# A change to a kernel

A Trainium2 kernel in raw Bass. Each change is traced through the code before it is run; then its result is given, and at the end why.

## The inputs

The reference program's inputs, by name, type and shape:

~~~text
x: float32 [12500, 128]
src: int32 [212500]
dst: int32 [212500]
edge_type_8: int32 [212500]
L0_gnn_W1: float32 [8, 128, 128]
L0_gnn_loop1: float32 [128, 128]
L0_gnn_b1: float32 [128]
L0_gnn_W2: float32 [8, 128, 128]
L0_gnn_loop2: float32 [128, 128]
L0_gnn_b2: float32 [128]
L1_gnn_W: float32 [128, 128]
L1_gnn_b: float32 [128]
L1_gnn_gamma: float32 [128]
L1_gnn_beta: float32 [128]
L2_gnn_W: float32 [128, 128]
L2_gnn_b: float32 [128]
L2_gnn_attn: float32 [1, 4, 64]
~~~

## The kernel

This version passes the check below. Parts that the changes do not touch are left out, as marked.

~~~python
import concourse.bass as bass
from concourse import mybir
from contextlib import ExitStack
F32, I32, BF16 = mybir.dt.float32, mybir.dt.int32, mybir.dt.bfloat16
ALU = mybir.AluOpType
ACT = mybir.ActivationFunctionType
AX = mybir.AxisListType
P = 128
N, D, E, R = 12500, 128, 212500, 8
HEADS, HD = 4, 32
NB = -(-N // P)
LAST = N - (NB - 1) * P
ET = -(-E // P)
# ... lines 14 to 16 left out
K = 8
RING = 4
MAX_STEPS = ET + NB - 1
NG = -(-MAX_STEPS // (K * RING)) * RING
NS = NG * K
SC = -(-NS // P)
SW = SC * P
RW = D + HEADS
ROWS = NB * P
EROWS = ET * P
LN_EPS = BN_EPS = 1e-5
SLOPE = 0.2
# ... lines 29 to 34 stand in the diff
        self.eng, self.sem, self.n, self.at = eng, sem, 0, 0
    def inc(self, ins):
        ins.then_inc(self.sem, 1)
        self.n += 1
        return ins
    def hold(self):
        self.eng.wait_ge(self.sem, self.at + self.n)
    def step(self, ins):
        self.inc(ins)
        self.hold()
# ... lines 45 to 50 left out
def build_gnn(nc, x, src, dst, etype, W1, loop1, b1, W2, loop2, b2, lw, lb, gamma, beta, gw, gb, attn, out):
    ctx = ExitStack()
    sb = lambda name, shape, dt=F32: ctx.enter_context(nc.sbuf_tensor(name, shape, dt))
    sem = lambda name: ctx.enter_context(nc.semaphore(name))
    dram = lambda name, shape, dt=F32: nc.dram_tensor(name, shape, dt, kind="Internal").ap()
    with ctx:
        X = sb("X", [P, NB, D])
        ACC = sb("ACC", [P, NB, RW])
        IDXA = sb("IDXA", [P, SW], I32)
        DLOA = sb("DLOA", [P, SW])
        DSTA = sb("DSTA", [P, SW])
# ... lines 62 to 70 stand in the diff
        WT = sb("WT", [P, (R + 1) * D])
        BIAS = sb("BIAS", [P, RW + HEADS])
        IOTA = sb("IOTA", [P, P])
        PCOL = sb("PCOL", [P, 1])
        IDENT = sb("IDENT", [P, P])
# ... lines 76 to 82 left out
        RSTD, NMR = sb("RSTD", [P, NB]), sb("NMR", [P, NB])
        SCR = sb("SCR", [P, 4, 4 * P])
        HB, HT = sb("HB", [P, 2, D]), sb("HT", [P, 2, D])
        SM = sb("SM", [P, 6, K * HEADS])
        SI = sb("SI", [P, NB, 2 * HEADS])
        MJ = sb("MJ", [P, NB, HEADS])
        PSUM = ctx.enter_context(nc.psum_tensor("PSUM", [P, 8 * 512], F32))
        PS = [PSUM[:, i * 512:(i + 1) * 512] for i in range(8)]
# ... lines 91 to 96 left out
        def bcast(ap, *shape):
            return ap.broadcast_to(list(shape))
        words = ACC[:].rearrange("p b w -> p (b w)")
        used = [0]
        def part(n):
            a = words[:, used[0]:used[0] + n]
            used[0] += n
            return a
        s_ld = [sem(f"s_ld{i}") for i in range(6)]
        s_bad, chains = sem("s_bad"), []
        s_k, s_pk, s_v = sem("s_k"), sem("s_pk"), sem("s_v")
# ... lines 108 to 114 stand in the diff
        JUNKS = [JUNK, POSA[:, 0:EC], DLOA[:, 0:EC]]
        SIGNS = [a.bitcast(BF16)[:, 0:EC] for a in (SLOB[:, 0:SW // 2], SLOB[:, SW // 2:SW], DSTA[:, 0:SW // 2])]
        SRCF = IDXA[:, 0:EC].bitcast(F32)
        assert (NB + 1) % len(JUNKS) == 0
        IOTI = G[:].rearrange("p r k w -> p (r k w)")[:, 0:SW].bitcast(I32)
# ... lines 120 to 127 left out
        SE, FL, COL, RH = cut(NB, 2), cut(NB, 2).bitcast(I32), cut(NB, 8), cut(NB, 2)
# ... lines 129 to 236 left out
        with nc.Block() as block:
# ... lines 238 to 280 left out
            def _(q):
                q.memset(X[:, NB - 1, :], 0.0).then_inc(s_v, 1)
# ... lines 283 to 288 left out
                c.inc(q.memset(MTAIL[:, D + 1:D + 2], -FAR))
                c.inc(q.memset(TAILI[:, 0:P], -1))
                c.hold()
# ... lines 292 to 297 stand in the diff
                c.inc(q.memset(BAD, 0.0))
                c.inc(q.tensor_scalar(NTHR, THR, -1.0, 0.5, ALU.mult, ALU.add))
                q.wait_ge(s_ld[1], 16)
                c.inc(q.tensor_copy(SRCF[0:EP, :], EDG[1][0:EP, :].bitcast(I32)))
# ... lines 302 to 332 left out
        with nc.Block() as block:
            @block.gpsimd
            def _(q):
                q.wait_ge(s_tix, 1)
                for col in range(SC):
                    if col >= 2:
                        q.wait_ge(s_tix, col)
                    q.indirect_dma_start(EGI[col % 2], None, ET1,
                                         bass.IndirectOffsetOnAxis(ap=TIX[:, col:col + 1], axis=0)).then_inc(s_eg, 16)
                    q.wait_ge(s_eg, 16 * (col + 1))
            @block.vector
# ... lines 344 to 350 stand in the diff
                    c.step(q.tensor_copy(SE, PS[0][0:NB, 0:2]))
                    start, end = SE[:, 0:1], SE[:, 1:2]
                    c.inc(q.tensor_copy(FL[:, 0:1], start))
                    c.inc(q.tensor_scalar(COL[:, 0:1], end, -1.0, None, ALU.add))
                    c.inc(q.tensor_tensor(COL[:, 1:2], end, start, ALU.is_gt))
                    c.hold()
                    c.step(q.tensor_copy(FL[:, 1:2], COL[:, 0:1]))
                    c.step(q.tensor_scalar(FL, FL, 7, None, ALU.arith_shift_right))
# ... lines 359 to 364 stand in the diff
                    c.step(q.tensor_copy(COL[:, 6:7], PS[1][0:NB, 0:1]))
                    c.inc(q.tensor_tensor(COL[:, 7:8], COL[:, 6:7], COL[:, 5:6], ALU.add))
                    c.inc(q.tensor_tensor(RH[:, 1:2], COL[:, 2:3], COL[:, 6:7], ALU.subtract))
                    c.inc(q.tensor_scalar(RH[:, 0:1], PCOL[0:NB, :], float(-NB), None, ALU.add))
# ... lines 369 to 375 left out
                    q.sem_inc(s_v, 1)
                    pe += 1
                    q.wait_ge(s_pe, pe)
                    bstep = SLOB[:] if s else DSTA[:]
                    for k in range(0, SW, 512):
# ... lines 381 to 400 stand in the diff
                    c.step(q.tensor_scalar(TMPW[:, 0:SC], TMPW[:, 0:SC], float(ET - 1), None, ALU.min))
                    c.step(q.tensor_copy(TIX, TMPW[:, 0:SC]))
                    q.sem_inc(s_tix, 1)
                    for col in range(SC):
# ... lines 405 to 417 left out
                        q.sem_inc(s_v, 1)
            @block.tensor
            def _(q):
                v = 2
                for s, cnt in ((0, CNTA), (1, CNTB)):
                    v += 1
                    q.wait_ge(s_v, v)
# ... lines 425 to 458 left out
        SIW, MJW = SI[:].rearrange("p b h -> p (b h)"), MJ[:].rearrange("p b h -> p (b h)")
        def wait(q, s, v):
            if not (isinstance(v, int) and v <= 0):
                q.wait_ge(s, v)
        def is_first(g):
            return isinstance(g, int) and g == 0
# ... lines 465 to 470 left out
        def words_of(q, table, at, n, top):
            if q.engine not in spare:
                spare[q.engine] = [q.alloc_register(f"word{k}") for k in range(K)]
            regs = spare[q.engine][:n]
            q.load(regs, table[0:1, bass.ds(at, n)])
            return [q.snap(r, min_val=0, max_val=top) for r in regs]
        def blocks(q, breg, g):
            return words_of(q, breg, g * K, K, NB - 1)
        pool = [sem(f"work{i}") for i in range(20)]
        assert [s.num for s in pool] == list(range(pool[0].num, pool[0].num + len(pool)))
        in_use = [0]
        def own(name):
            in_use[0] += 1
            return pool[in_use[0] - 1]
# ... lines 485 to 518 left out
            def body(j):
                for u in range(2):
                    front(u, j * 2 + u)
                    if u or not is_first(j):
                        back(1 - u, j * 2 + u - 1, j - 1 + u)
# ... lines 524 to 528 left out
        def dense(tag, normed, load, width, bias_at, table, before=None, prepare=None):
# ... lines 530 to 539 left out
            with nc.Block() as block:
# ... lines 541 to 544 left out
                        def body(j):
                            for u in range(2):
                                b = j * 2 + u
                                q.wait_ge(s_ea, b + 1)
                                q.wait_ge(s_ev, b * 2 + 1)
                                q.dma_start(tabv[:, bass.ds(b, 1), :], stage[:, u:u + 1, :]).then_inc(s_st[u], 16)
# ... lines 551 to 559 left out
                def _(q):
                    if normed:
                        norm_scalar(q, s_var, s_std, s_norm)
                    def front(u, b):
                        wait(q, s_tr, b - 1)
                        if normed:
                            q.activation(HB[:, u, :], XW[:, bass.ds(b * D, D)], ACT.Relu,
                                         bias=NMR[:, bass.ds(b, 1)], scale=RSTD[:, bass.ds(b, 1)]).then_inc(s_h, 1)
# ... lines 568 to 601 left out
                def _(q):
# ... lines 603 to 610 left out
                    def back(u, b, j):
# ... lines 612 to 617 left out
                        q.matmul(PS[4 + 3 * u][:, 0:aw], HT[:, u, :], WT[:, bias_at:width], start=True, stop=True).then_inc(s_mm, 1)
                    overlapped(q, front, back)
        def load_relations(W, wl, bias):
            def load(q, s):
                q.dma_start(WT[:, 0:R * D].rearrange("d (r h) -> d r h", r=R), W.rearrange("r d h -> d r h")).then_inc(s, 16)
                q.dma_start(WT[:, R * D:(R + 1) * D], wl).then_inc(s, 16)
                q.dma_start(BIAS[:, 0:D], bias.partition_broadcast(P)).then_inc(s, 16)
            load.total = 48
            return load
        IOTP = PS[7][:, 0:P]
        def one_hot(q, r, dlo, g, op=ALU.is_equal, iota=IOTA[:]):
            return q.tensor_tensor(OH[:, r % 2], bcast(iota.unsqueeze(1), P, K, P),
                                   bcast(dlo[:, bass.ds(g * K, K)].unsqueeze(2), P, K, P), op)
        def slot(k):
            return PS[k // 2][:, (k % 2) * 256:(k % 2) * 256 + RW]
        def groups(q, body):
            def ring(j):
# ... lines 635 to 640 stand in the diff
                wait(q, s_add, g * K + h * K // 2 + k)
                a = acc_of(regs[k], w)
                q.tensor_tensor(a, a, slot(h * 4 + k)[:, 0:w], ALU.add).then_inc(s_add, 1)
        def gather(q, r, table, row, s_got):
            for k in range(K):
                q.indirect_dma_start(G[:, r, k, 0:row], None, table,
                                     bass.IndirectOffsetOnAxis(ap=IDS[:, r, k:k + 1], axis=0)).then_inc(s_got[r], 16)
        def sum_pass(tag, table, row, w, rank):
            fresh()
            s_ids, s_oh, s_mm, s_add = own(tag + "ids"), own(tag + "oh"), own(tag + "mm"), own(tag + "add")
            s_got = [sem(tag + f"got{r}") for r in range(RING)]
# ... lines 652 to 655 left out
            with nc.Block() as block:
                @block.scalar
                def _(q):
                    def body(j, r, g):
                        wait(q, s_mm, 2 * (g - RING + 1))
                        q.copy(IDS[:, r, :], IDXA[:, bass.ds(g * K, K)]).then_inc(s_ids, 1)
# ... lines 662 to 664 left out
                    def body(j, r, g):
                        wait(q, s_ids, g + 1)
                        q.nop(nofuse=True)
                        gather(q, r, table, row, s_got)
                    groups(q, body)
                @block.vector
                def _(q):
# ... lines 672 to 701 left out
                    def body(j, r, g):
                        wait(q, s_mm, 2 * (g - 1))
                        one_hot(q, r, DLOA, g, iota=IOTP).then_inc(s_oh, 1)
                        if not rank:
                            regs = blocks(q, BREGA, g)
# ... lines 707 to 721 left out
                    def ring(j):
                        for r in range(RING):
                            body(j, r, j * RING + r)
# ... lines 725 to 755 left out
        def scatter_pass(tag):
# ... lines 757 to 759 left out
            with nc.Block() as block:
                @block.scalar
                def _(q):
                    def body(j, r, g):
                        wait(q, s_sc[r], 16 * K * j)
                        q.copy(IDS[:, r, :], POSA[:, bass.ds(g * K, K)]).then_inc(s_ids, 1)
                        for h in range(2):
                            q.wait_ge(s_tr, 2 * g + h + 1)
                            wait(q, s_mm, 2 * g + h - 1)
                            q.copy(SCR[:, h, :], PS[4 + h][:]).then_inc(s_ot, 1)
# ... lines 770 to 776 left out
                    def body(j, r, g):
                        wait(q, s_tr, 2 * (g - 1))
                        one_hot(q, r, DLOA, g, iota=IOTP).then_inc(s_oh, 1)
                        wait(q, s_sc[r], 16 * K * j)
                        srci = SM[:, r, 0:K].bitcast(I32)
                        q.tensor_scalar(srci, IDXA[:, bass.ds(g * K, K)], 3, None, ALU.arith_shift_right).then_inc(s_x, 1)
                        q.tensor_copy(G[:, r, :, D + 2], DSTA[:, bass.ds(g * K, K)]).then_inc(s_x, 1)
                        q.wait_ge(s_x, 3 * g + 2)
                        q.tensor_copy(G[:, r, :, D + 1], srci).then_inc(s_x, 1)
                        for h in range(2):
                            q.wait_ge(s_mm, 2 * g + h + 1)
                            for n in range(2):
                                q.tensor_copy(G[:, r, h * 4 + 2 * n:h * 4 + 2 * n + 2, 0:D],
                                              PS[2 * h + n][:].rearrange("p (s w) -> p s w", s=2)[:, :, 0:D]).then_inc(s_cp, 1)
                    groups(q, body)
                @block.tensor
                def _(q):
                    def body(j, r, g):
                        regs = blocks(q, BREGA, g)
# ... lines 796 to 801 left out
                        for h in range(2):
# ... lines 803 to 807 left out
                            m.then_inc(s_mm, 1)
                    groups(q, body)
                @block.gpsimd
                def _(q):
                    def body(j, r, g):
                        q.wait_ge(s_ids, g + 1)
                        q.wait_ge(s_x, 3 * g + 3)
                        q.wait_ge(s_cp, 4 * g + 4)
                        q.nop(nofuse=True)
                        for k in range(K):
                            q.indirect_dma_start(MSG, bass.IndirectOffsetOnAxis(ap=IDS[:, r, k:k + 1], axis=0), G[:, r, k, :], None,
                                                 bounds_check=E - 1, oob_is_err=False).then_inc(s_sc[r], 16)
                    groups(q, body)
                    for s in s_sc:
                        q.wait_ge(s, 16 * K * (NG // RING))
        def message_pass(tag, w):
            fresh()
            s_oh, s_mm, s_add, s_c, s_z = (own(tag + n) for n in ("oh", "mm", "add", "c", "z"))
            s_got = [own(tag + f"got{r}") for r in range(RING)]
            tiles = MSG.rearrange("(t p) w -> t p w", p=P)
            with nc.Block() as block:
                def load(q, parity):
                    def body(j, r, g):
# ... lines 831 to 837 stand in the diff
                    groups(q, body)
                @block.sync
# ... lines 840 to 845 left out
                def _(q):
                    def body(j, r, g):
                        q.wait_ge(s_got[r], 16 * K * (j + 1))
                        q.nop(nofuse=True)
                        at = bass.ds(g * K, K)
                        q.tensor_copy(IDXB[:, at], G[:, r, :, D + 2]).then_inc(s_c, 1)
                        q.tensor_tensor(SLOB[:, at], G[:, r, :, D + 1], SLOB[:, at], ALU.subtract).then_inc(s_c, 1)
                    groups(q, body)
                @block.vector
# ... lines 855 to 885 stand in the diff
                wait(q, s_use, n - 1)
                q.dma_start(STG[n % 2], HROWV[:, n * CH:(n + 1) * CH, 0:D]).then_inc(s_row[n % 2], 16)
        def batch_norm_stage(tag):
            fresh()
            s_row, s_use, s_p, s_c, s_m, s_sq, s_pe, s_g = ([own(tag + "row0"), own(tag + "row1")], own(tag + "use"), own(tag + "p"),
# ... lines 891 to 903 left out
            with nc.Block() as block:
# ... lines 905 to 947 left out
                def _(q):
# ... lines 949 to 951 left out
                            q.wait_ge(s_use, NCH + n - 1)
                        q.activation(STG[n % 2], ACC[:, n * CH:(n + 1) * CH, 0:D], ACT.Square).then_inc(s_sq, 1)
# ... lines 954 to 964 stand in the diff
                    def body(j, r, g):
                        q.wait_ge(s_got[r], 16 * K * (j + 1))
                        q.dma_start(keep[:, bass.ds(g, 1), :], G[:, r, :, :].rearrange("p k w -> p (k w)").unsqueeze(1)).then_inc(s_st[r], 16)
                    groups(q, body)
                    for s in s_st:
                        q.wait_ge(s, 16 * (NG // RING))
                @block.gpsimd
                def _(q):
# ... lines 973 to 979 stand in the diff
                @block.scalar
# ... lines 981 to 1020 stand in the diff
                        for k in (2 * n, 2 * n + 1):
                            wait(q, s_mx, g * K + k)
                            a = MJW[:, bass.ds(regs[k] * HEADS, HEADS)]
# ... lines 1024 to 1054 stand in the diff
                def _(q):
                    c = Chain(q, s_c)
# ... lines 1057 to 1089 stand in the diff
                        q.wait_ge(s_ex, g + 1)
                        q.nop(nofuse=True)
                        rows = G[:, r, :, 0:D].rearrange("p k (h f) -> p k h f", h=HEADS)
                        q.tensor_tensor(rows, rows, bcast(G[:, r, :, D:RW].unsqueeze(3), P, K, HEADS, HD), ALU.mult).then_inc(s_wt, 1)
# ... lines 1094 to 1138 stand in the diff
        sum_pass("g1", TAB, D, D, False)
        def load_square(W, bias, more=None):
            def load(q, s):
                q.dma_start(WT[:, 0:D], W).then_inc(s, 16)
                q.dma_start(BIAS[:, 0:D], bias.partition_broadcast(P)).then_inc(s, 16)
# ... lines 1144 to 1167 left out
        s_row, s_use, s_c, s_var, s_std, s_norm, s_h, s_o = ([own("f_row0"), own("f_row1")], own("f_use"), own("f_c"), own("f_var"), own("f_std"),
                                                             own("f_norm"), own("f_h"), own("f_o"))
        with nc.Block() as block:
# ... lines 1171 to 1197 left out
            def _(q):
                norm_scalar(q, s_var, s_std, s_norm)
                with q.Fori(0, NB) as b:
                    q.activation(words[:, bass.ds(b * RW, D)], XW[:, bass.ds(b * D, D)], ACT.Relu,
                                 bias=NMR[:, bass.ds(b, 1)], scale=RSTD[:, bass.ds(b, 1)]).then_inc(s_h, 1)
        with nc.Block() as block:
            s_z = own("f_z")
# ... lines 1205 to 1209 left out
        s_c, s_f, s_o = own("e_c"), own("e_f"), own("e_o")
# ... lines 1211 to 1242 left out
~~~

## The check

Each version is built for the chip and then run in the instruction-level simulator with its race detector on. The run must end, and the outputs must be finite and agree with the reference within bounds. A version can fail by a data race, a semaphore race, a deadlock, NaN or inf, wrong values, a read of memory that it has not written, or a refusal by the build. The simulator fills memory that was never written with NaN and refuses most reads of bytes that still belong to an earlier tile.

## Change 1, to the kernel above

~~~diff
--- before.py
+++ after.py
@@ -29,6 +29,7 @@
 BIG = 1e30
 FAR = float(1 << 20)
 CH = 14
+WIN = 9
 NCH = NB // CH
 class Chain:
     def __init__(self, eng, sem):
@@ -62,9 +63,11 @@
         POSA = sb("POSA", [P, SW])
         IDXB = DSTA[:].bitcast(I32)
         SLOB = sb("SLOB", [P, SW])
-        BREGA = sb("BREGA", [1, SW], I32)
-        BREGB = sb("BREGB", [1, SW], I32)
-        TREGB = sb("TREGB", [1, SW], I32)
+        REGS = sb("REGS", [P, SW], I32)
+        BREGA, BREGB, TREGB, WOFFB = (REGS[i * 32:i * 32 + 1, :] for i in range(4))
+        GB = sb("GB", [1, NG], I32)
+        ZERO = sb("ZERO", [P, 512], BF16)
+        IDENTB = sb("IDENTB", [P, P], BF16)
         G = sb("G", [P, RING, K, RW])
         OH = sb("OH", [P, 2, K, P])
         IDS = sb("IDS", [P, RING, K], I32)
@@ -108,7 +111,7 @@
         s_pe, s_eg, s_tix = sem("s_pe"), sem("s_eg"), sem("s_tix")
         EDG = [part(EC), part(EC)]
         EDF = part(EC)
-        SELX, ITER, TMPW = part(SW), part(SW), part(SW)
+        SELX, ITER, TMPW, GBF = part(SW), part(SW), part(SW), part(NG)
         EGI = [part(3 * P).bitcast(I32) for _ in range(2)]
         EGF = part(3 * P)
         JUNK = OH[:].rearrange("p a k n -> p (a k n)")[:, 0:EC]
@@ -292,6 +295,8 @@
                 q.sem_inc(s_v, 1)
                 q.wait_ge(s_pk, 10)
                 c.inc(q.tensor_scalar(IDENT[:], IOTA[:], PCOL[:], None, ALU.is_equal))
+                c.inc(q.tensor_scalar(IDENTB[:], IOTA[:], PCOL[:], None, ALU.is_equal))
+                c.inc(q.memset(ZERO[:], 0.0))
                 c.inc(q.tensor_scalar(UST[:], IOTA[:], PCOL[:], None, ALU.is_gt))
                 c.inc(q.tensor_scalar(USTB[:], IOTA[:], PCOL[:], None, ALU.is_gt))
                 c.inc(q.tensor_scalar(LINB[:], IOTA[:], PCOL[:], None, ALU.is_le))
@@ -344,7 +349,8 @@
             def _(q):
                 c = chains[0]
                 pe = 0
-                for s, (breg, treg) in enumerate(((BREGA, None), (BREGB, TREGB))):
+                for s, at_row in enumerate((0, 32)):
+                    row = slice(at_row, at_row + 1)
                     q.sem_inc(s_v, 1)
                     pe += 1
                     q.wait_ge(s_pe, pe)
@@ -359,6 +365,7 @@
                     c.step(q.tensor_copy(COL[:, 2:4], FL))
                     c.step(q.tensor_tensor(COL[:, 4:5], COL[:, 3:4], COL[:, 2:3], ALU.subtract))
                     c.step(q.scalar_tensor_tensor(COL[:, 5:6], COL[:, 4:5], 1.0, COL[:, 1:2], ALU.add, ALU.mult))
+                    c.step(q.tensor_scalar(COL[:, 5:6], COL[:, 5:6], 1.0, None, ALU.max))
                     q.sem_inc(s_v, 1)
                     pe += 1
                     q.wait_ge(s_pe, pe)
@@ -381,20 +388,31 @@
                         w = min(512, SW - k)
                         c.inc(q.tensor_scalar(bstep[:, k:k + w], PS[2 + k // 512][:, 0:w], float(NB), None, ALU.add))
                     c.hold()
-                    c.step(q.tensor_scalar(TMPW[0:1, :], bstep[0:1, :], float(NB - 1), None, ALU.min))
-                    c.inc(q.tensor_copy(breg[:], TMPW[0:1, :]))
+                    c.step(q.tensor_scalar(TMPW[:], bstep, float(NB - 1), None, ALU.min))
+                    c.inc(q.tensor_copy(REGS[row, :], TMPW[row, :]))
                     c.inc(q.tensor_scalar(bstep, bstep, float(P), None, ALU.mult))
                     c.hold()
                     q.sem_inc(s_v, 1)
                     pe += 1
                     q.wait_ge(s_pe, pe)
                     if s:
+                        blk = TMPW.rearrange("p (g k) -> p g k", k=K)
+                        far = SELX.rearrange("p (g k) -> p g k", k=K)
+                        c.step(q.tensor_scalar(GBF, blk[:, 0:NG, 0], float(NB - WIN), None, ALU.min))
+                        c.inc(q.tensor_copy(GB[:], GBF[0:1, :]))
+                        c.step(q.tensor_tensor(far[:, 0:NG], blk[:, 0:NG], bcast(GBF.unsqueeze(2), P, NG, K), ALU.subtract))
+                        off, far = TMPW[:, 0:NS], SELX[:, 0:NS]
+                        c.step(q.tensor_scalar(off, far, 3.0, float(512 - 3 * RW), ALU.is_ge, ALU.mult))
+                        c.step(q.scalar_tensor_tensor(off, far, float(RW), off, ALU.mult, ALU.add))
+                        c.step(q.tensor_scalar(far, far, 6.0, float(512 - 3 * RW), ALU.is_ge, ALU.mult))
+                        c.step(q.tensor_tensor(off, off, far, ALU.add))
+                        c.step(q.tensor_copy(WOFFB[:, 0:NS], off[96:97, :]))
                         for k in range(0, SW, 512):
                             w = min(512, SW - k)
-                            c.inc(q.tensor_tensor(TMPW[0:1, k:k + w], PS[2 + k // 512][0:1, 0:w], ITER[0:1, k:k + w], ALU.add))
+                            c.inc(q.tensor_tensor(TMPW[:, k:k + w], PS[2 + k // 512][:, 0:w], ITER[:, k:k + w], ALU.add))
                         c.hold()
-                        c.step(q.tensor_scalar(TMPW[0:1, :], TMPW[0:1, :], float(ET - 1), None, ALU.min))
-                        c.step(q.tensor_copy(treg[:], TMPW[0:1, :]))
+                        c.step(q.tensor_scalar(TMPW[:], TMPW[:], float(ET - 1), None, ALU.min))
+                        c.step(q.tensor_copy(TREGB, TMPW[64:65, :]))
                         continue
                     tl = PS[2][:, 0:SC]
                     c.step(q.tensor_tensor(TMPW[:, 0:SC], tl, ISTEP, ALU.add))
@@ -635,6 +653,26 @@
                 for r in range(RING):
                     body(j, r, j * RING + r)
             loop(q, NG // RING, ring)
+        def window(n):
+            return PSUM[:, n * 1536:(n + 1) * 1536]
+        def clear(q, n):
+            for i in range(3):
+                q.matmul(PS[n * 3 + i][:, 0:3 * RW], ZERO[:, 0:P], ZERO[:, 0:3 * RW], start=True, stop=False, skip_group_check=True)
+        def into_window(q, n, off, w, hot, rows):
+            return q.matmul(window(n)[:, bass.ds(off, w)], hot, rows, start=False, stop=False, skip_group_check=True)
+        def add_window(q, s_mm, s_add, n, g):
+            [base] = words_of(q, GB, g, 1, NB - WIN)
+            wait(q, s_mm, g + 1)
+            wait(q, s_add, g)
+            a = words[:, bass.ds(base * RW, WIN * RW)].rearrange("p (a c) -> p a c", a=3)
+            q.tensor_tensor(a, a, window(n).rearrange("p (a c) -> p a c", a=3)[:, :, 0:3 * RW], ALU.add).then_inc(s_add, 1)
+        def rings(q, ring):
+            ring(0)
+            with q.Fori(1, NG // RING - 1) as j:
+                ring(j)
+            ring(NG // RING - 1)
+        def there(x):
+            return not isinstance(x, int) or 0 <= x < NG
         def add_half(q, s_mm, s_add, regs, g, h, w):
             wait(q, s_mm, 2 * g + h + 1)
             for k in range(K // 2):
@@ -831,7 +869,7 @@
                         if r % 2 != parity:
                             return
                         regs = words_of(q, TREGB, g * K, K, ET - 1)
-                        wait(q, s_mm, 2 * (g - RING + 1))
+                        wait(q, s_mm, g - RING + 1)
                         wait(q, s_oh, g - RING + 1)
                         for k in range(K):
                             q.dma_start(G[:, r, k, :], tiles[bass.ds(regs[k], 1), :, :].rearrange("o p w -> p (o w)")).then_inc(s_got[r], 16)
@@ -855,31 +893,26 @@
                 def _(q):
                     q.memset(words, 0.0).then_inc(s_z, 1)
                     q.wait_ge(s_z, 1)
-                    def adds(g):
-                        regs = blocks(q, BREGB, g)
-                        for h in range(2):
-                            add_half(q, s_mm, s_add, regs[h * 4:h * 4 + 4], g, h, w)
                     def body(j, r, g):
                         q.wait_ge(s_c, 2 * g + 2)
-                        wait(q, s_mm, 2 * (g - 1))
+                        wait(q, s_mm, g - 1)
                         one_hot(q, r, SLOB, g).then_inc(s_oh, 1)
                         if not is_first(g):
-                            adds(g - 1)
-                    groups(q, body)
-                    adds(NG - 1)
+                            add_window(q, s_mm, s_add, (r + 1) % 2, g - 1)
+                    groups(q, body)
+                    add_window(q, s_mm, s_add, 1, NG - 1)
                 @block.tensor
                 def _(q):
-                    sums(q, s_got, s_oh, s_add, s_mm, w)
-        def sums(q, s_got, s_oh, s_add, s_mm, w):
-            def body(j, r, g):
-                q.wait_ge(s_got[r], 16 * K * (j + 1))
-                q.wait_ge(s_oh, g + 1)
-                for h in range(2):
-                    wait(q, s_add, (g - 1) * K + (h + 1) * K // 2)
-                    for k in range(h * 4, h * 4 + 4):
-                        m = q.matmul(slot(k)[:, 0:w], OH[:, r % 2, k, :], G[:, r, k, 0:w], start=True, stop=True)
-                    m.then_inc(s_mm, 1)
-            groups(q, body)
+                    def body(j, r, g):
+                        regs = words_of(q, WOFFB, g * K, K, 1536 - RW)
+                        wait(q, s_add, g - 1)
+                        clear(q, r % 2)
+                        q.wait_ge(s_got[r], 16 * K * (j + 1))
+                        q.wait_ge(s_oh, g + 1)
+                        for k in range(K):
+                            m = into_window(q, r % 2, regs[k], w, OH[:, r % 2, k, :], G[:, r, k, 0:w])
+                        m.then_inc(s_mm, 1)
+                    groups(q, body)
         STG = [GW[:, i * CH * D:(i + 1) * CH * D].rearrange("p (b d) -> p b d", b=CH) for i in range(2)]
         def load_rows(q, s_row, s_use):
             for n in range(NCH):
@@ -954,11 +987,23 @@
                     q.wait_ge(s_p, 1)
                     q.activation(VAR, VAR, ACT.Sqrt).then_inc(s_sq, 1)
         PAIRS = K // 2
+        READY = 9
         def largest_pass(tag):
             fresh()
-            s_ids, s_oh, s_v, s_tr, s_red, s_mx, s_c = (own(tag + n) for n in ("ids", "oh", "v", "tr", "red", "mx", "c"))
+            s_ids, s_oh, s_tn, s_nt, s_pc, s_ts, s_sj, s_step, s_red, s_mx, s_c = (own(tag + n) for n in (
+                "ids", "oh", "tn", "nt", "pc", "ts", "sj", "step", "red", "mx", "c"))
             s_got, s_st = [sem(tag + f"got{r}") for r in range(RING)], [own(tag + f"st{r}") for r in range(RING)]
             keep = KEEP.rearrange("g p w -> p g w")
+            wtb, scrb = WT[:].bitcast(BF16), SCR[:].rearrange("p a c -> p (a c)").bitcast(BF16)
+            SEL = wtb[0:3 * K, 0:K * P].rearrange("p (k n) -> p k n", k=K)
+            NEGI = wtb[:, K * P:(K + 1) * P]
+            ohb = OH[:].rearrange("p a k n -> p (a k n)").bitcast(BF16)
+            MASK = [ohb[:, i * K * P:(i + 1) * K * P].rearrange("p (k n) -> p k n", k=K) for i in range(2)]
+            TURN = [scrb[:, i * K * P:(i + 1) * K * P].rearrange("p (k e) -> p k e", k=K) for i in range(2)]
+            ROWS = [scrb[0:3 * K, (4 + i) * 512:(5 + i) * 512] for i in range(2)]
+            PIECES = [HT[:, i, :].bitcast(BF16)[:, 0:HEADS * 3 * K].rearrange("p (h q k) -> p h q k", h=HEADS, q=3) for i in range(2)]
+            REST = SM[:, 1, :].rearrange("p (h k) -> p h k", h=HEADS)
+            MASKT, ROWST = PS[4].bitcast(BF16), PS[5].bitcast(BF16)[0:3 * K, 0:512]
             with nc.Block() as block:
                 @block.sync
                 def _(q):
@@ -973,7 +1018,7 @@
                     def body(j, r, g):
                         q.wait_ge(s_ids, g + 1)
                         wait(q, s_st[r], 16 * j)
-                        wait(q, s_v, (g - RING + 1) * K)
+                        wait(q, s_pc, 4 * (g - RING + 1))
                         q.nop(nofuse=True)
                         gather(q, r, HROW, RW, s_got)
                     groups(q, body)
@@ -981,40 +1026,83 @@
                 def _(q):
                     def ids(r, g):
                         q.copy(IDS[:, r, :], IDXB[:, bass.ds(g * K, K)]).then_inc(s_ids, 1)
-                    def body(j, r, g):
-                        q.wait_ge(s_got[r], 16 * K * (j + 1))
-                        q.wait_ge(s_oh, g + 1)
-                        for k in range(K):
-                            wait(q, s_tr, g * K + k - 3)
-                            for hd in range(HEADS):
-                                m = q.activation(SCR[:, k % 4, hd * P:(hd + 1) * P], OH[:, r % 2, k, :], ACT.Identity,
-                                                 bias=G[:, r, k, D + hd:D + hd + 1], scale=-BIG)
-                            m.then_inc(s_v, 1)
+                    def masks(r, g):
+                        q.wait_ge(s_tn, g + 1)
+                        wait(q, s_step, PAIRS * (g - 1))
+                        q.copy(TURN[r % 2], MASKT.rearrange("p (k e) -> p k e", k=K)).then_inc(s_nt, 1)
+                    def body(j, r, g):
+                        masks(r + 1, g + 1)
+                        q.wait_ge(s_ts, g + 1)
+                        q.copy(ROWS[r % 2], ROWST).then_inc(s_sj, 1)
                         ids((r + 2) % RING, g + 2)
                     for g in range(2):
                         ids(g, g)
+                    masks(0, 0)
                     groups(q, body)
                 @block.tensor
                 def _(q):
-                    def body(j, r, g):
+                    q.wait_ge(s_c, READY)
+                    def masks(r, g):
+                        q.wait_ge(s_oh, g + 1)
+                        wait(q, s_nt, g)
                         for k in range(K):
-                            q.wait_ge(s_v, g * K + k + 1)
-                            wait(q, s_red, (g - 1) * PAIRS + k // 2 + 1)
-                            for hd in range(HEADS):
-                                m = q.transpose(PS[k][:, hd * P:(hd + 1) * P], SCR[:, k % 4, hd * P:(hd + 1) * P], IDENT[:])
-                            m.then_inc(s_tr, 1)
+                            m = q.transpose(MASKT[:, k * P:(k + 1) * P], MASK[r % 2][:, k, :], IDENTB[:])
+                        m.then_inc(s_tn, 1)
+                    def body(j, r, g):
+                        masks(r + 1, g + 1)
+                        q.wait_ge(s_pc, 4 * (g + 1))
+                        wait(q, s_sj, g)
+                        for hd in range(HEADS):
+                            m = q.transpose(ROWST[:, hd * P:(hd + 1) * P], PIECES[r % 2][:, hd].rearrange("p q k -> p (q k)"), IDENTB[:])
+                        m.then_inc(s_ts, 1)
+                        q.wait_ge(s_nt, g + 1)
+                        q.wait_ge(s_sj, g + 1)
+                        for n in range(PAIRS):
+                            wait(q, s_red, PAIRS * g + n - 1)
+                            for k in (2 * n, 2 * n + 1):
+                                bank = PS[k % 4]
+                                q.matmul(bank, SEL[:, k, :], ROWS[r % 2], start=True, stop=False)
+                                m = q.matmul(bank.rearrange("p (h e) -> p h e", h=HEADS), NEGI, bcast(TURN[r % 2][:, k, :].unsqueeze(1), P, HEADS, P),
+                                             start=False, stop=True)
+                            m.then_inc(s_step, 1)
+                    masks(0, 0)
                     groups(q, body)
                 @block.vector
                 def _(q):
                     c = Chain(q, s_c)
+                    c.inc(q.tensor_copy(IOTP, IOTA[:]))
                     c.inc(q.memset(MJ[:], -BIG))
-                    c.step(q.memset(words, 0.0))
+                    c.inc(q.memset(words, 0.0))
+                    c.inc(q.tensor_scalar(NEGI, IDENT[:], -BIG, None, ALU.mult))
+                    oct_i, octave, within = HB[:, 0, 0:1].bitcast(I32), HB[:, 0, 1:2], HB[:, 0, 2:3]
+                    c.step(q.tensor_copy(oct_i, PCOL[:]))
+                    c.step(q.tensor_scalar(oct_i, oct_i, 3, None, ALU.arith_shift_right))
+                    c.step(q.tensor_copy(octave, oct_i))
+                    c.step(q.scalar_tensor_tensor(within, octave, -8.0, PCOL[:], ALU.mult, ALU.add))
+                    c.step(q.tensor_scalar(SEL, bcast(IOTA[0:3 * K, 0:K].unsqueeze(2), 3 * K, K, P), within[0:3 * K, :], None, ALU.is_equal))
+                    assert c.n == READY
+                    def mask(r, g):
+                        wait(q, s_tn, g - 1)
+                        q.tensor_tensor(MASK[r % 2], bcast(IOTP.unsqueeze(1), P, K, P),
+                                        bcast(SLOB[:, bass.ds(g * K, K)].unsqueeze(2), P, K, P), ALU.not_equal).then_inc(s_oh, 1)
+                    def pieces(j, r, g):
+                        high, mid, low = (PIECES[r % 2][:, :, i, :] for i in range(3))
+                        scores = G[:, r, :, D:RW].rearrange("p k h -> p h k")
+                        q.wait_ge(s_got[r], 16 * K * (j + 1))
+                        wait(q, s_ts, g - 1)
+                        q.tensor_copy(high, scores).then_inc(s_pc, 1)
+                        q.wait_ge(s_pc, 4 * g + 1)
+                        q.tensor_tensor(REST, scores, high, ALU.subtract).then_inc(s_pc, 1)
+                        q.wait_ge(s_pc, 4 * g + 2)
+                        q.tensor_copy(mid, REST).then_inc(s_pc, 1)
+                        q.wait_ge(s_pc, 4 * g + 3)
+                        q.tensor_tensor(low, REST, mid, ALU.subtract).then_inc(s_pc, 1)
                     def reduced(n):
                         return SM[:, 0, n * 2 * HEADS:(n + 1) * 2 * HEADS]
                     def reduce(g, n):
-                        q.wait_ge(s_tr, g * K + 2 * n + 2)
+                        q.wait_ge(s_step, PAIRS * g + n + 1)
                         wait(q, s_mx, (g - 1) * K + 2 * n + 2)
-                        q.tensor_reduce(reduced(n), PSUM[:, n * 1024:(n + 1) * 1024].rearrange("p (h e) -> p h e", e=P), AX.X,
+                        q.tensor_reduce(reduced(n), PSUM[:, (n % 2) * 1024:(n % 2 + 1) * 1024].rearrange("p (h e) -> p h e", e=P), AX.X,
                                         ALU.max).then_inc(s_red, 1)
                     def largest(g, n, regs):
                         wait(q, s_red, g * PAIRS + n + 1)
@@ -1024,31 +1112,47 @@
                             q.tensor_tensor(a, a, SM[:, 0, k * HEADS:(k + 1) * HEADS], ALU.max).then_inc(s_mx, 1)
                     def body(j, r, g):
                         regs = blocks(q, BREGB, g)
-                        wait(q, s_v, K * g)
-                        one_hot(q, r + 1, SLOB, g + 1, ALU.not_equal).then_inc(s_oh, 1)
+                        mask(r + 1, g + 1)
+                        pieces(j, r, g)
                         for n in range(PAIRS):
                             reduce(g, n)
                             if n:
                                 largest(g, n - 1, regs)
                         largest(g, PAIRS - 1, regs)
-                    one_hot(q, 0, SLOB, 0, ALU.not_equal).then_inc(s_oh, 1)
+                    mask(0, 0)
                     groups(q, body)
         def attention_pass(tag):
             fresh()
             s_got = [own(tag + f"got{r}") for r in range(RING)]
-            s_c, s_oh, s_tr, s_ot, s_sc, s_z, s_ex, s_wt, s_mm, s_add = (own(tag + n) for n in ("c", "oh", "tr", "ot", "sc", "z", "ex", "wt", "mm", "add"))
+            s_c, s_oh, s_of, s_tr, s_ot, s_sc, s_z, s_ex, s_wt, s_mm, s_add = (own(tag + n) for n in (
+                "c", "oh", "of", "tr", "ot", "sc", "z", "ex", "wt", "mm", "add"))
             keep = KEEP.rearrange("g p w -> p g w")
-            hots = [a.rearrange("p (k n) -> p k n", k=K) for a in
-                    (OH[:, 0].rearrange("p k n -> p (k n)"), OH[:, 1].rearrange("p k n -> p (k n)"), POSA[:, 0:K * P], WT[:, 0:K * P])]
-            def scores_of(r):
-                return PS[6 + r % 2][:, 0:K * 2 * HEADS].rearrange("p (k h) -> p k h", k=K)
-            def z_of(r):
-                return SM[:, r % 2, :].rearrange("p (k h) -> p k h", k=K)
+            wide = 6 * HEADS
+            HOT = [a.bitcast(BF16)[:, i * K * P:(i + 1) * K * P].rearrange("p (k n) -> p k n", k=K) for a in (WT[:], POSA[:]) for i in range(2)]
+            scrb = SCR[:].rearrange("p a c -> p (a c)").bitcast(BF16)
+            TURN = [scrb[:, i * K * P:(i + 1) * K * P].rearrange("p (k e) -> p k e", k=K) for i in range(4)]
+            SIP = DSTA[:].bitcast(BF16)[:, 0:NB * wide]
+            HOTT = PS[6].bitcast(BF16)
+            def scores_of(n):
+                return PS[7][:, n * K * wide:(n + 1) * K * wide].rearrange("p (k q h) -> p k q h", k=K, q=3)
+            def sums_of(n):
+                return SM[:, 2 * n:2 * n + 2, :].rearrange("p a c -> p (a c)").rearrange("p (k h) -> p k h", k=K)
+            def z_of(n):
+                return SM[:, 4 + n, :].rearrange("p (k h) -> p k h", k=K)
+            def behind(j, r, d):
+                return j * RING + r + d, (r + d) % RING, j + (r + d) // RING
+            def schedule(q, early, body):
+                for i in range(-early, 0):
+                    body(0, i)
+                def ring(j):
+                    for r in range(RING):
+                        body(j, r)
+                rings(q, ring)
             with nc.Block() as block:
                 @block.sync
                 def _(q):
                     def body(j, r, g):
-                        wait(q, s_mm, 2 * (g - RING + 1))
+                        wait(q, s_mm, g - RING + 1)
                         q.dma_start(G[:, r, :, :].rearrange("p k w -> p (k w)").unsqueeze(1), keep[:, bass.ds(g, 1), :]).then_inc(s_got[r], 16)
                     groups(q, body)
                 @block.vector
@@ -1057,33 +1161,47 @@
                     mi = SI[:, :, HEADS:2 * HEADS]
                     c.step(q.tensor_tensor(mi, SI[:, :, 0:HEADS], MJ[:], ALU.add))
                     c.step(q.scalar_tensor_tensor(mi, mi, SLOPE, mi, ALU.mult, ALU.max))
-                    def weights(j, r, g):
-                        z = z_of(r)
-                        q.wait_ge(s_sc, g + 1)
-                        q.wait_ge(s_got[r], 16 * (j + 1))
-                        wait(q, s_ex, g - 1)
-                        q.tensor_tensor(z, scores_of(r)[:, :, 0:HEADS], G[:, r, :, D:RW], ALU.add).then_inc(s_z, 1)
-                        q.wait_ge(s_z, 4 * g + 1)
+                    high, mid, low = (SIP.rearrange("p (b q h) -> p b q h", b=NB, q=3)[:, :, i, :] for i in range(3))
+                    rest = POSA[:, 0:NB * 2 * HEADS].rearrange("p (b h) -> p b h", b=NB)
+                    c.step(q.tensor_copy(high, SI[:]))
+                    c.step(q.tensor_tensor(rest, SI[:], high, ALU.subtract))
+                    c.step(q.tensor_copy(mid, rest))
+                    c.step(q.tensor_tensor(low, rest, mid, ALU.subtract))
+                    def hot(j, r, d):
+                        x, rx, jx = behind(j, r, d)
+                        if not there(x):
+                            return
+                        wait(q, s_tr, x - 3)
+                        wait(q, s_of, x - 3)
+                        q.tensor_tensor(HOT[rx], bcast(IOTA[:].unsqueeze(1), P, K, P),
+                                        bcast(SLOB[:, bass.ds(x * K, K)].unsqueeze(2), P, K, P), ALU.is_equal).then_inc(s_oh, 1)
+                    def exponents(j, r, d):
+                        x, rx, jx = behind(j, r, d)
+                        if not there(x):
+                            return
+                        z, both = z_of(rx % 2), sums_of(rx % 2)
+                        q.wait_ge(s_sc, x + 1)
+                        wait(q, s_ex, x - 1)
+                        q.tensor_reduce(both, scores_of(rx % 2).rearrange("p k q h -> p k h q"), AX.X, ALU.add).then_inc(s_z, 1)
+                        q.wait_ge(s_got[rx], 16 * (jx + 1))
+                        q.wait_ge(s_z, 5 * x + 1)
+                        q.tensor_tensor(z, both[:, :, 0:HEADS], G[:, rx, :, D:RW], ALU.add).then_inc(s_z, 1)
+                        q.wait_ge(s_z, 5 * x + 2)
                         q.scalar_tensor_tensor(z, z, SLOPE, z, ALU.mult, ALU.max).then_inc(s_z, 1)
-                        q.wait_ge(s_z, 4 * g + 2)
-                        q.tensor_tensor(z, z, scores_of(r)[:, :, HEADS:2 * HEADS], ALU.subtract).then_inc(s_z, 1)
-                        q.wait_ge(s_z, 4 * g + 3)
+                        q.wait_ge(s_z, 5 * x + 3)
+                        q.tensor_tensor(z, z, both[:, :, HEADS:2 * HEADS], ALU.subtract).then_inc(s_z, 1)
+                        q.wait_ge(s_z, 5 * x + 4)
                         q.tensor_scalar(z, z, 0.0, None, ALU.min).then_inc(s_z, 1)
-                    def adds(g):
-                        regs = blocks(q, BREGB, g)
-                        for h in range(2):
-                            add_half(q, s_mm, s_add, regs[h * 4:h * 4 + 4], g, h, RW)
-                    def next_one_hot(r, g):
-                        q.tensor_tensor(hots[r], bcast(IOTA[:].unsqueeze(1), P, K, P),
-                                        bcast(SLOB[:, bass.ds(g * K, K)].unsqueeze(2), P, K, P), ALU.is_equal).then_inc(s_oh, 1)
-                    def body(j, r, g):
-                        next_one_hot((r + 1) % RING, g + 1)
-                        weights(j, r, g)
-                        if not is_first(g):
-                            adds(g - 1)
-                    next_one_hot(0, 0)
-                    groups(q, body)
-                    adds(NG - 1)
+                    def add(j, r, d):
+                        x, rx, jx = behind(j, r, d)
+                        if there(x):
+                            add_window(q, s_mm, s_add, rx % 2, x)
+                    def body(j, r):
+                        add(j, r, -1)
+                        exponents(j, r, 2)
+                        hot(j, r, 4)
+                    schedule(q, 4, body)
+                    add(NG // RING, 0, -1)
                 @block.gpsimd
                 def _(q):
                     def body(j, r, g):
@@ -1094,45 +1212,71 @@
                     groups(q, body)
                 @block.scalar
                 def _(q):
-                    def copies(g):
-                        for h in range(2):
-                            q.wait_ge(s_tr, 2 * g + h + 1)
-                            wait(q, s_sc, g)
-                            q.copy(SCR[:, h, :], PS[4 + h]).then_inc(s_ot, 1)
-                    def body(j, r, g):
-                        q.wait_ge(s_z, 4 * g + 4)
-                        q.activation(G[:, r, :, D:RW], z_of(r), ACT.Exp).then_inc(s_ex, 1)
-                        copies(g + 1)
-                    copies(0)
-                    groups(q, body)
+                    def plain(j, r, d):
+                        x, rx, jx = behind(j, r, d)
+                        if not there(x):
+                            return
+                        q.wait_ge(s_oh, x + 1)
+                        wait(q, s_mm, x - 1)
+                        q.copy(OH[:, rx % 2], HOT[rx]).then_inc(s_of, 1)
+                    def turned(j, r, d):
+                        x, rx, jx = behind(j, r, d)
+                        if not there(x):
+                            return
+                        q.wait_ge(s_tr, x + 1)
+                        wait(q, s_sc, x - 3)
+                        q.copy(TURN[rx], HOTT.rearrange("p (k e) -> p k e", k=K)).then_inc(s_ot, 1)
+                    def weights(j, r, d):
+                        x, rx, jx = behind(j, r, d)
+                        if not there(x):
+                            return
+                        q.wait_ge(s_z, 5 * x + 5)
+                        q.activation(G[:, rx, :, D:RW], z_of(rx % 2), ACT.Exp).then_inc(s_ex, 1)
+                    def body(j, r):
+                        plain(j, r, 1)
+                        turned(j, r, 3)
+                        weights(j, r, 2)
+                    schedule(q, 3, body)
                 @block.tensor
                 def _(q):
-                    q.wait_ge(s_c, 2)
-                    def scores(r, g):
-                        regs = blocks(q, BREGB, g)
-                        q.wait_ge(s_oh, g + 1)
-                        for h in range(2):
-                            wait(q, s_ot, 2 * g + h - 1)
-                            for k in range(4):
-                                m = q.transpose(PS[4 + h][:, k * P:(k + 1) * P], hots[r][:, h * 4 + k, :], IDENT[:])
-                            m.then_inc(s_tr, 1)
-                        wait(q, s_z, 4 * (g - 1) - 1)
-                        for h in range(2):
-                            q.wait_ge(s_ot, 2 * g + h + 1)
-                            for k in range(4):
-                                m = q.matmul(scores_of(r)[:, h * 4 + k, :], SCR[:, h, k * P:(k + 1) * P],
-                                             SIW[:, bass.ds(regs[h * 4 + k] * 2 * HEADS, 2 * HEADS)], start=True, stop=True)
+                    q.wait_ge(s_c, 6)
+                    def scores(j, r, d):
+                        x, rx, jx = behind(j, r, d)
+                        if not there(x):
+                            return
+                        regs = blocks(q, BREGB, x)
+                        q.wait_ge(s_ot, x + 1)
+                        wait(q, s_z, 5 * (x - 2) + 1)
+                        for k in range(K):
+                            m = q.matmul(scores_of(rx % 2)[:, k].rearrange("p q h -> p (q h)"), TURN[rx][:, k, :],
+                                         SIP[:, bass.ds(regs[k] * wide, wide)], start=True, stop=True)
                         m.then_inc(s_sc, 1)
-                    def body(j, r, g):
-                        scores((r + 1) % RING, g + 1)
-                        q.wait_ge(s_wt, g + 1)
-                        for h in range(2):
-                            wait(q, s_add, (g - 1) * K + (h + 1) * K // 2)
-                            for k in range(h * 4, h * 4 + 4):
-                                m = q.matmul(slot(k), hots[r][:, k, :], G[:, r, k, :], start=True, stop=True)
-                            m.then_inc(s_mm, 1)
-                    scores(0, 0)
-                    groups(q, body)
+                    def turn(j, r, d):
+                        x, rx, jx = behind(j, r, d)
+                        if not there(x):
+                            return
+                        q.wait_ge(s_oh, x + 1)
+                        wait(q, s_ot, x)
+                        for k in range(K):
+                            m = q.transpose(HOTT[:, k * P:(k + 1) * P], HOT[rx][:, k, :], IDENTB[:])
+                        m.then_inc(s_tr, 1)
+                    def main(j, r, d):
+                        x, rx, jx = behind(j, r, d)
+                        if not there(x):
+                            return
+                        regs = words_of(q, WOFFB, x * K, K, 1536 - RW)
+                        wait(q, s_add, x - 1)
+                        clear(q, rx % 2)
+                        q.wait_ge(s_of, x + 1)
+                        q.wait_ge(s_wt, x + 1)
+                        for k in range(K):
+                            m = into_window(q, rx % 2, regs[k], RW, OH[:, rx % 2, k, :], G[:, rx, k, :])
+                        m.then_inc(s_mm, 1)
+                    def body(j, r):
+                        scores(j, r, 2)
+                        turn(j, r, 3)
+                        main(j, r, 0)
+                    schedule(q, 3, body)
         dense("d0", True, load_relations(W1, loop1, b1), (R + 1) * D, R * D, True)
         sum_pass("g0", TAB, D, D, True)
         dense("d1", False, load_relations(W2, loop2, b2), (R + 1) * D, R * D, True)
~~~

### Trace

1. The diff, in its order, without judgement.
- `WIN = 9`; `REGS [P, SW]` replaces three `[1, SW]` tables, with `WOFFB` as a fourth row; `GB`, `ZERO`, `IDENTB` and `GBF` are new.
- Preparation: block counts get a floor of 1, and group bases and window offsets are computed.
- Helpers: `window`, `clear`, `into_window`, `add_window`, `rings`, `there`.
- `message_pass`: accumulates in banks 0-2 or 3-5, with one `s_mm` and one `s_add` per group.
- `largest_pass`: bf16 masks and score pieces, steps in PS[0..3], MASKT in PS[4], ROWST in PS[5], IOTP in PS[7].
- `attention_pass`: windows in banks 0-5, HOTT in PS[6], both score halves in PS[7], and a skewed schedule.

2. Sizes. NB = 98, ET = 1661, MAX_STEPS = 1758, NG = 220, NS = 1760, SW = 1792. A `[1, SW]` tensor reserves its bytes on every partition, so SBUF falls by 21504 - 7168 - 880 - 1024 - 256 = 12176 bytes. `GBF` adds 220 words to the carve of ACC (12936 words); lines 14 to 16, with `EC`, are left out, so that total cannot be formed.

3. Does the floor of 1 overflow the steps? If m blocks are non-empty, they use at most ET + m - 1 steps. The other 98 - m use one each, giving ET + 97 = MAX_STEPS. This closes.

4. Are the register rows written under their names? `row` is 0:1, then 32:33, matching BREGA and BREGB. TREGB (row 64) copies `TMPW[64:65, :]`, and WOFFB (row 96) copies `off[96:97, :]`. Partition 64 of the PSUM tile sums depends on matmuls in lines 425 to 458 and on ITER's fill, both left out. The printed `bstep` reads do use all partitions of the corresponding banks for the block sums.

5. Do offsets stay in bank? Eight consecutive steps advance at most 7 blocks; the clamp to base 89 allows delta 8. Offsets are 0, 132, 264, then 512 (396 + 116), 644, 776, then 1024, 1156, 1288. The last ends at 1420, below 1536, and no output crosses a bank. `far` is read for the multiply by RW before its overwrite. The accumulator slice ends at 89*132 + 1188 = 12936, exactly ACC's width.

6. Does accumulation start from zero? `clear` issues start=True with ZERO over columns 0:396 in all three banks. The Trainium skill's PSUM page says such a matmul clears bits across its bank and sets those it writes; later start=False matmuls add. TensorE matmuls complete in order. This closes.

7. `message_pass` by hand. At g=0 PE clears window 0. At g=2 it waits `s_add` >= 1, the add of g=0. Vector at g=1 adds window (1+1)%2 = 0 after `s_mm` >= 1. The last add, g=219, uses window 1. OH reuse waits `s_mm` >= g-1, so group g-2 has finished. This closes.

8. `largest_pass` setup. Increments before SEL are IOTP, MJ, words, NEGI, then five steps: nine, equal to READY. SEL has 24 rows, with `within` = p mod 8, so it selects the three bf16 pieces of one k. ROWS is 512 wide and fills one bank. Masked entries gain about -1e30 and unmasked ones gain 0.

9. `largest_pass` reuse.
- MASK waits `s_tn` >= g-1; TURN waits all steps of group g-2; PIECES waits `s_ts` >= g-1. REST is protected because `s_pc` >= 4g+1 includes the previous group's fourth increment.
- Pair n waits reduction n-2 and uses the other two banks, so Vector and PE never share a bank there.
- The extra mask at g=220 reads SLOB columns 1760:1768, inside 1792, and the semaphore pool use is 15 of 20.

10. Could the attention skew deadlock?
- Vector starts hot0, hot1, exp0, hot2, exp1, hot3. PE starts turn0, scores0, turn1, scores1, turn2, scores2, turn3, main0. Scalar starts turned0, turned1, weights0, plain0, turned2, weights1.
- Each wait names earlier work: exp0 needs scores0, which needs turned0, which needs turn0, which needs hot0. main0 needs plain0 and weights0.
- In a middle trip add(i-1) needs main(i-1), whose inputs come from earlier steps. The last `hot` in the Fori is 53*4 + 3 + 4 = 219; the static last ring drops x >= 220. No cycle appears.

11. Attention buffers. `s_c` reaches 2 + 4 = 6, as PE waits. HOT[x%4] waits transposes and copies through x-4; TURN waits `s_sc` >= x-3; z waits `s_ex` >= x-1. SIP uses 2352 of 3584 bf16 columns. `rest` in POSA is finished before hot2 writes there. Bytes are ordered.

12. Are the banks ordered too? `scores_of(n)` is `PS[7][:, n * K * wide:(n + 1) * K * wide]`: columns 0:192 and 192:384 of a single 2 KiB bank. The replaced code alternated PS[6] and PS[7]. PE writes scores(x) after `q.wait_ge(s_ot, x + 1)` and `wait(q, s_z, 5 * (x - 2) + 1)`, that is after reduction x-2 only. Vector runs reduction x-1 after `q.wait_ge(s_sc, x)`.

13. Take x=1. PE needs `s_ot` >= 2; the `s_z` bound is -4 and is skipped. Vector's reduction 0 needs `s_sc` >= 1. Does another edge order them? `s_ot` = 2 needs turned1, turn1 and hot1. hot1 is issued before exp0, so it does not depend on reduction 0. PE may write columns 192:384 while Vector reads 0:192.

14. A middle trip, x=10. PE requires `s_z` >= 41, reduction 8. Reduction 9 requires `s_sc` >= 10. Before scores10, PE runs main7, which needs weights7 and plain7. turned10 needs only turn10, `s_sc` >= 7 and prior Scalar work, which reaches weights8 at step 6 (plain7, turned9, weights8) and then plain8. None needs reduction 9. The pair is unordered through the whole pass.

15. Is disjointness of columns enough? The Trainium skill's PSUM page says a TensorE write and a VectorE access to one bank and quadrant at once is a collision even at disjoint columns, and asks for semaphore guards by bank. Both accesses span all four quadrants.

16. Other bank pairs hold: HOTT copy x-1 precedes turn x through `s_ot` >= x, and the window banks are ordered by `s_mm` and `s_add`. No wrong value or NaN was found along the printed lines.

17. Forecast: the one printed fault is the unordered use of PS[7] by scores(x) and reduction x-1, a PSUM bank conflict. It depends on overlap, or on the detector treating PSUM by bank; by bytes alone the accesses are disjoint, and the version would then likely pass. The hidden matmul partitions of step 4 rank below it.

Verdict before the run: it fails with a data race (chance of passing: 50 in 100).

### Result

The version failed with a data race.

~~~text
PsumBankConflict: PSUM bank conflict (core 0): PE WRITE(PSUM) and the earlier DVE READ(PSUM) both use PSUM bank 7, partitions 0-31, and nothing orders them: the earlier instruction is DVE instruction #16691 and engine PE is only synchronized with DVE instructions through #16690.
Prior Instruction I-11772 : DVE TensorReduce wait:S[work9]>=1 out=[dt.float32@SM_set:[[192, 128], [1, 64]]] in=[dt.float32@PSUM_set+3584:[[4096, 128], [24, 8], [1, 8], [8, 3]]] op=AluOpType.add axis=AxisListType.X  update:S[work10]++1
Current Instruction I-12489 :  PE Matmult out=[dt.float32@PSUM_set+3776:[[4096, 128], [1, 24]]] in=[dt.bfloat16@DSTA_set:R[PE_tmp_12487][[3584, 128], [1, 24]], dt.bfloat16@SCR_set+1024:[[4096, 128], [1, 128]]] start_tensor_calc=True stop_tensor_calc=True tile_size=(128, 128) tile_position=(0, 0) 
~~~

## Trying a fix

Steps 12 to 14: bank 7 holds both halves. DVE #16691, the TensorReduce waiting on work9 >= 1, is reduction 0; the PE Matmult at +3776 is scores(1), 192 words past +3584. The `s_z` wait must count reduction x-1; a second bank is unavailable beside windows and HOTT.

~~~diff
--- before.py
+++ after.py
@@ -1247,5 +1247,5 @@
                         regs = blocks(q, BREGB, x)
                         q.wait_ge(s_ot, x + 1)
-                        wait(q, s_z, 5 * (x - 2) + 1)
+                        wait(q, s_z, 5 * (x - 1) + 1)
                         for k in range(K):
                             m = q.matmul(scores_of(rx % 2)[:, k].rearrange("p q h -> p (q h)"), TURN[rx][:, k, :],
~~~

Scores(x) now starts after reduction x-1, and reduction x already waits for scores(x), so bank 7 alternates. The new risk is a deadlock: in PE trip i, scores(i+2) needs reduction i+1, which Vector issues in trip i-1 after add(i-2) and needs only scores(i+1). Main(i-2) and scores(i+1) come earlier on PE, so no cycle forms. At x=0 the bound is -4. Wrong values after this first stop remain possible. Chance of passing: 86 in 100.

The patched version passed the check.

The run confirms that the wait removes the bank 7 conflict and brings no deadlock; the patched version was not run on a chip. The patch cures the fault: scores(x), and with it the TensorE work queued behind it, now starts after reduction x-1. The forecast's "needs only scores(i+1)" is false: `wait(q, s_ex, x - 1)` in `exponents` also asks for weights(i-1), which Scalar issues in its trip i-3, two before Vector's trip i-1, so no cycle follows.

## Why change 1 failed

The Trainium skill's PSUM page decides the case: accesses by two engines must be kept apart in time by bank and quadrant, not by columns. It measures error 1004 and wrong read data when TensorE writes while VectorE reads disjoint columns, so on a chip the reduction could read wrong data and the run end with error 1004 when the two overlap (not run). Before the change, `PS[6 + r % 2]` gave neighbouring groups different banks.

The trace in hindsight. The verdict was right. Steps 12 to 15 decided it, and step 13's case x=1 is the pair in the message.

Step 8 is loose in its wording: the fifth step it counts is `SEL` itself, and `ROWS` lies in SBUF; it is the matmul's 512-wide output in PSUM that fills a bank. These numbers hold on recount: 12176 bytes saved, 1758 steps, last window column 1420, `READY` 9, last Fori `hot` at 219, and 41 at x=10.

Steps 2 and 4 rested on left-out lines, for the carve of ACC and for partition 64 of the tile sums. The patched version leaves both as they are, so neither fails this check.

Step 17's doubt whether the detector goes by bank or by bytes is settled: by bank. The trace named no second fault.

To carry over. When two buffers that alternated between PSUM banks are moved into one bank, check that any two accesses to it by different engines that share a 32-partition quadrant are ordered, reads and writes alike, whatever columns they touch; a wait two groups back is enough only where the two buffers lie in separate banks or separate quadrants.
